# A change to a kernel

A Trainium2 kernel in raw Bass. Each change is traced through the code before it is run; then its result is given, and at the end why.

## The inputs

From the reference program:

~~~python
kernel_name = 'mk_conv_seq_d2_conv_nchw512_r2_3fd8e4'
~~~

The reference program's inputs, by name, type and shape:

~~~text
x: float32 [2, 256, 48, 48]
L0_conv_Wq: float32 [256, 256]
L0_conv_bq: float32 [256]
L0_conv_Wk: float32 [256, 256]
L0_conv_bk: float32 [256]
L0_conv_Wv: float32 [256, 256]
L0_conv_bv: float32 [256]
L0_conv_Wo: float32 [256, 256]
L0_conv_bo: float32 [256]
L0_conv_W1: float32 [1024, 256]
L0_conv_b1: float32 [1024]
L0_conv_g1: float32 [1024]
L0_conv_be1: float32 [1024]
L0_conv_W2: float32 [256, 1024]
L0_conv_b2: float32 [256]
L0_conv_g2: float32 [256]
L0_conv_be2: float32 [256]
L1_conv_g: float32 [1, 256, 1, 1]
L1_conv_w_qkv: float32 [768, 256]
L1_conv_w_out: float32 [256, 256]
L1_conv_b_out: float32 [256]
~~~

## The kernel

This version passes the check below. Parts that the changes do not touch are left out, as marked.

~~~python
from contextlib import ExitStack
import numpy as np
import concourse.bass as bass
from concourse import mybir
F32 = mybir.dt.float32
F32R = mybir.dt.float32r
I32 = mybir.dt.int32
ALU = mybir.AluOpType
ACT = mybir.ActivationFunctionType
AX = mybir.AxisListType
P = 128
B, C, N = 2, 256, 48 * 48
KC = C // P
HEADS, D = 8, 32
MLP = 1024
MT = MLP // P
TOPK = 64
BN_EPS = 1e-5
SCALE = float(D) ** -0.5
BANK = 512
PAIR = 2 * P
PAIRS = N // PAIR
MCH = N // P
PRE = 6
PCOLS = N // PRE
PM = PCOLS // P
HEAD_STEPS = B * HEADS
ALL_PAIRS = HEAD_STEPS * PAIRS
CHUNK = 36
CHUNKS = N // CHUNK
KEEP = 3
CAND = CHUNKS * KEEP + 8
ROUNDS = TOPK // 8
LOWEST = -3.0e38
STEEP = 2.0 ** 60
SCOLS = [(c, min(BANK, N - c)) for c in range(0, N, BANK)]
TGROUPS = [(m, min(4, MCH - m)) for m in range(0, MCH, 4)]
NTG = len(TGROUPS)
def cols(start, n):
    return slice(start, start + n) if isinstance(start, int) else bass.ds(start, n)
class Tally:
    semaphore = None
def wait_alone(engine, semaphore, value):
    engine.wait_ge(semaphore, value)
    engine.sem_inc(Tally.semaphore, 1)
def constants(nc, ctx):
    sb = lambda name, shape, dt=F32: ctx.enter_context(nc.sbuf_tensor(name, shape, dt))
    k = {
        "ident": sb("ident", [P, P]),
        "ones": sb("ones", [P, P]),
        "ones_r": sb("ones_r", [P, P], F32R),
# ... lines 52 to 55 left out
    made = ctx.enter_context(nc.semaphore("constants_made"))
    Tally.semaphore = ctx.enter_context(nc.semaphore("waits_alone"))
    with nc.Block() as block:
        @block.gpsimd
        def _(pool):
            pool.memset(k["ident"][:, :], 0.0).then_inc(made, 1)
            pool.wait_ge(made, 1)
            pool.affine_select(out=k["ident"][:, :], in_=k["ident"][:, :], compare_op=ALU.not_equal,
                               fill=1.0, base=0, pattern=[[-1, P]],
                               channel_multiplier=1).then_inc(made, 1)
        @block.vector
        def _(dve):
            dve.memset(k["ones"][:, :], 1.0)
            dve.memset(k["ones_r"][:, :].bitcast(F32), 1.0)
            for quadrant in range(4):
                rows = slice(D * quadrant, D * quadrant + D)
                dve.memset(k["k_low"][rows, :], float(quadrant >= 2))
                dve.memset(k["q_low"][rows, :], float(quadrant % 2))
            dve.wait_ge(made, 2)
            for quadrant in range(4):
                rows = slice(D * quadrant, D * quadrant + D)
                dve.tensor_copy(k["add_up"][rows, :], k["ident"][rows, rows])
    return k
def over_steps(engine, step):
    with engine.Fori(0, HEADS) as h:
        for b in range(B):
            head = h * B + b
            with engine.Fori(0, PRE // 2) as half:
                for r in range(2):
                    step(head * PAIRS + half * 2 + r, half * 2 + r, (b + r) % 2, h, b, head)
            for i in range(PRE, PAIRS):
                step(head * PAIRS + i, i, (b + i) % 2, h, b, head)
class BankUses:
    def __init__(self, av, before):
        self.plain, self.preparing, self.before = av + 1, av + 4, before
        self.head = PAIRS * self.plain + 3 * PRE
    def __call__(self, head, i):
        if isinstance(i, int) and i >= PRE:
            return head * self.head + self.before + PRE * self.preparing + (i - PRE) * self.plain
        return head * self.head + self.before + i * self.preparing
def load_projections(sync, w_s, drams, h, loaded):
    for t, w in zip(w_s, drams):
        for r in range(t.shape[2] // D):
            sync.dma_start(t[:, :, D * r:D * r + D], w[h]).then_inc(loaded, 16)
class Shared:
    def __init__(self, nc, ctx, cst, xs, name, ahead, uses):
        sb = lambda n, shape, dt=F32: ctx.enter_context(nc.sbuf_tensor(name + n, shape, dt))
        sem = lambda n: ctx.enter_context(nc.semaphore(name + n))
        self.cst, self.xs, self.uses = cst, xs, uses
        self.ahead = ahead
        self.wq_s, self.wk_s, self.wv_s = sb("wq", [P, KC, 4 * D]), sb("wk", [P, KC, 4 * D]), sb("wv", [P, KC, D])
        self.bq_s, self.bk_s, self.bv_s = sb("bq", [P, HEADS + 1]), sb("bk", [P, HEADS + 1]), sb("bv", [D, HEADS + 1])
        self.k_raw, self.k_part = sb("k_raw", [P, PCOLS]), sb("k_part", [P, PCOLS], F32R)
        self.q_raw, self.q_part = sb("q_raw", [P, PAIR]), sb("q_part", [P, PAIR], F32R)
        self.k_stack = [sb(f"k_stack{n}", [P, N], F32R) for n in range(2)]
        self.q_stack = [sb(f"q_stack{n}", [P, PAIR], F32R) for n in range(2)]
        self.v_cols = sb("v_cols", [D, PCOLS])
        self.o_head = [sb(f"o_head{n}", [D, N]) for n in range(2)]
        self.bank = ctx.enter_context(nc.psum_tensor(name + "bank", [P, BANK], F32))
        self.x_loaded, self.bias_loaded = sem("x_loaded"), sem("bias_loaded")
        self.wq_loaded, self.wkv_loaded = sem("wq_loaded"), sem("wkv_loaded")
        self.buffers_set = sem("buffers_set")
        self.bank_filled, self.bank_kept = sem("bank_filled"), sem("bank_kept")
        self.k_stack_ready, self.q_stack_ready = sem("k_stack_ready"), sem("q_stack_ready")
        self.o_ready, self.o_stored = sem("o_ready"), sem("o_stored")
        self.pool_order = sem("pool_order")
    def load_first(self, sync, w_q, w_k, w_v, biases):
        load_projections(sync, (self.wk_s, self.wv_s), (w_k, w_v), 0, self.wkv_loaded)
        load_projections(sync, (self.wq_s,), (w_q,), 0, self.wq_loaded)
        if biases:
            sync.wait_ge(self.buffers_set, 1)
            for t, src in zip((self.bq_s, self.bk_s, self.bv_s), biases):
                for r in range(t.shape[0] // D):
                    sync.dma_start(t[D * r:D * r + D, 0:HEADS],
                                   src).then_inc(self.bias_loaded, 16)
    def load_and_store(self, sync, w_q, w_k, w_v, ao, wait_written):
# ... lines 132 to 136 left out
        def per_head(h, h_next):
            sync.wait_ge(self.bank_filled, self.uses(h * B, PRE))
            load_projections(sync, (self.wk_s, self.wv_s), (w_k, w_v), h_next, self.wkv_loaded)
            store(h, 0)
            sync.wait_ge(self.bank_filled, self.uses(h * B + 1, PAIRS - self.ahead - 1) + 1)
            load_projections(sync, (self.wq_s,), (w_q,), h_next, self.wq_loaded)
            store(h, 1)
# ... lines 144 to 147 left out
    def bank_free(self, pe, use):
        if not (isinstance(use, int) and use == 0):
            wait_alone(pe, self.bank_kept, use)
    def project(self, pe, use, out, weights, b, col, n):
        self.bank_free(pe, use)
        for kc in range(KC):
            last = pe.matmul(out, weights[:, kc, :], self.xs[:, kc, b, cols(col, n)],
                             start=kc == 0, stop=kc == KC - 1)
        last.then_inc(self.bank_filled, 1)
    def project_q(self, pe, use, b, i):
        self.project(pe, use, self.bank[:, 0:PAIR], self.wq_s, b, i * PAIR, PAIR)
    def project_k(self, pe, use, b, c):
        self.project(pe, use, self.bank[:, 0:PCOLS], self.wk_s, b, c * PCOLS, PCOLS)
    def project_v(self, pe, use, b, c):
        self.project(pe, use, self.bank[0:D, 0:PCOLS], self.wv_s, b, c * PCOLS, PCOLS)
    def turn_v(self, pe, use):
        self.bank_free(pe, use)
        for m in range(PM):
            last = pe.transpose(self.bank[:, D * m:D * m + D], self.v_cols[:, P * m:P * m + P],
                                self.cst["ident"][0:D, 0:D])
        last.then_inc(self.bank_filled, 1)
    def keep(self, act, use, out, rows, n, bias):
        wait_alone(act, self.bank_filled, use + 1)
        act.activation(out, self.bank[0:rows, 0:n], ACT.Identity, bias=bias).then_inc(self.bank_kept, 1)
    def keep_q(self, act, use, h, pairs_before):
        if not (isinstance(pairs_before, int) and pairs_before == 0):
            act.wait_ge(self.q_stack_ready, pairs_before)
        self.keep(act, use, self.q_raw[:, :], P, PAIR, self.bq_s[:, cols(h, 1)])
    def keep_k(self, act, use, h, chunks_before):
        if not (isinstance(chunks_before, int) and chunks_before == 0):
            act.wait_ge(self.k_stack_ready, chunks_before)
        self.keep(act, use, self.k_raw[:, :], P, PCOLS, self.bk_s[:, cols(h, 1)])
    def keep_v(self, act, use, h):
        self.keep(act, use, self.v_cols[:, :], D, PCOLS, self.bv_s[:, cols(h, 1)])
    def split(self, pool, raw, low, part, out, order, done):
        pool.tensor_scalar(part, raw, 0.0, low[:, 0:1], ALU.add, ALU.mult).then_inc(self.pool_order, 1)
        pool.wait_ge(self.pool_order, order)
        pool.tensor_tensor(out, raw, part.bitcast(F32), ALU.subtract).then_inc(done, 1)
    def split_k(self, pool, use, b, c, order):
        wait_alone(pool, self.bank_kept, use + 1)
        self.split(pool, self.k_raw[:, :], self.cst["k_low"], self.k_part[:, :],
                   self.k_stack[b][:, cols(c * PCOLS, PCOLS)], order, self.k_stack_ready)
    def split_q(self, pool, use, parity, order):
        wait_alone(pool, self.bank_kept, use + 1)
        self.split(pool, self.q_raw[:, :], self.cst["q_low"], self.q_part[:, :],
                   self.q_stack[parity][:, :], order, self.q_stack_ready)
def attention_top(nc, cst, xs, x, w_q, w_k, w_v, b_q, b_k, b_v, ao):
    ctx = ExitStack()
    with ctx:
        sb = lambda name, shape, dt=F32: ctx.enter_context(nc.sbuf_tensor("a_" + name, shape, dt))
        sem = lambda name: ctx.enter_context(nc.semaphore("a_" + name))
        uses = BankUses(av=2, before=3 * PRE + 3)
        sh = Shared(nc, ctx, cst, xs, "a_", 3, uses)
        v_s = [sb(f"v{n}", [P, MCH, D]) for n in range(2)]
        scores = [sb(f"scores{n}", [P, N]) for n in range(4)]
        probs = [sb(f"probs{n}", [P, N]) for n in range(2)]
        probs_t = [sb(f"probs_t{n}", [P, MCH, P]) for n in range(2)]
        scratch = sb("scratch", [P, N])
        top8 = sb("top8", [P, 2, CHUNKS + 1, 8])
        cand = sb("cand", [P, 2, CAND])
        best = sb("best", [P, 2, TOPK])
        missed = sb("missed", [P, 2])
        flag, flag_t, flags = sb("flag", [P, D]), sb("flag_t", [P, D]), sb("flags", [1, P])
        any_missed = sb("any_missed", [1, 1], I32)
        steep_kth = [sb(f"steep_kth{n}", [P, 2]) for n in range(2)]
        minus_max = [sb(f"minus_max{n}", [P, 2]) for n in range(2)]
        above = sb("above", [P, 2])
        sums, one_by_sum = sb("sums", [P, 2]), sb("one_by_sum", [P, 2])
        diagonal = [sb(f"diagonal{n}", [P, P]) for n in range(2)]
        parts = sb("parts", [P, PAIR])
        ps_s = ctx.enter_context(nc.psum_tensor("a_ps_s", [P, 5 * BANK], F32))
        ps_t = [ctx.enter_context(nc.psum_tensor(f"a_ps_t{n}", [P, BANK], F32)) for n in range(2)]
        scores_done, scores_kept = sem("scores_done"), sem("scores_kept")
        kth_ready = sem("kth_ready")
        penalty_ready, masked_ready, probs_ready = sem("penalty_ready"), sem("masked_ready"), sem("probs_ready")
        turned, turned_kept = sem("turned"), sem("turned_kept")
        diagonal_ready = sem("diagonal_ready")
        tops_taken, dve_order = sem("tops_taken"), sem("dve_order")
        block = ctx.enter_context(nc.Block())
        @block.sync
        def _(sync):
            for b in range(B):
                for kc in range(KC):
                    sync.dma_start(xs[:, kc, b, :], x[b, kc * P:kc * P + P, :]).then_inc(sh.x_loaded, 16)
            sh.load_first(sync, w_q, w_k, w_v, (b_q, b_k, b_v))
            sh.load_and_store(sync, w_q, w_k, w_v, ao,
                              lambda head: sync.wait_ge(sh.bank_kept, uses(head, PAIRS)))
        @block.tensor
        def _(pe):
            def score(tile, u, parity, b, first=False):
                if not first:
                    pe.wait_ge(scores_kept, tile)
                for c, n in SCOLS:
                    last = pe.matmul(ps_s[:, c:c + n], sh.q_stack[parity][:, P * u:P * u + P],
                                     sh.k_stack[b][:, c:c + n], start=True, stop=True)
                last.then_inc(scores_done, 1)
            def turn(u, g):
                m0, n = TGROUPS[g]
                bank = ps_t[(NTG * u + g) % 2]
                for m in range(n):
                    last = pe.matmul(bank[:, P * m:P * m + P], probs[u][:, P * (m0 + m):P * (m0 + m) + P],
                                     diagonal[u][:, :], start=True, stop=True)
                last.then_inc(turned, 1)
            def weigh(tile, u, g, b):
                pe.wait_ge(turned_kept, tile * NTG + g + 1)
                m0, n = TGROUPS[g]
                for m in range(m0, m0 + n):
                    rows = slice(D * (m % 4), D * (m % 4) + D)
                    last = pe.matmul(sh.bank[rows, P * u:P * u + P], v_s[b][:, m, :], probs_t[u][:, m, :],
                                     start=m < 4, stop=m + 4 >= MCH)
                return last
            pe.wait_ge(sh.x_loaded, 16 * B * KC)
            pe.wait_ge(sh.wkv_loaded, 80)
            for c in range(PRE):
                sh.project_k(pe, 3 * c, 0, c)
                sh.project_v(pe, 3 * c + 1, 0, c)
                sh.turn_v(pe, 3 * c + 2)
            pe.wait_ge(sh.wq_loaded, 64)
            for n in range(3):
                sh.project_q(pe, 3 * PRE + n, 0, n)
            pe.wait_ge(sh.k_stack_ready, PRE)
            for n in range(2):
                pe.wait_ge(sh.q_stack_ready, n + 1)
                for u in range(2):
                    score(2 * n + u, u, n, 0, first=n + u == 0)
            pe.wait_ge(sh.q_stack_ready, 3)
            score(4, 0, 0, 0)
            def step(pair, i, parity, h, b, head):
                use = uses(head, i)
                tail = isinstance(i, int)
                if tail and i + 3 == PAIRS:
                    pe.wait_ge(sh.wq_loaded, 64 * (h + b + 1))
                if tail and i + 3 >= PAIRS:
                    sh.project_q(pe, use, 1 - b, i + 3 - PAIRS)
                else:
                    sh.project_q(pe, use, b, i + 3)
                if not tail:
                    pe.wait_ge(sh.wkv_loaded, 80 * (h + b + 1))
                    sh.project_k(pe, use + 1, 1 - b, i)
                    sh.project_v(pe, use + 2, 1 - b, i)
                    sh.turn_v(pe, use + 3)
                use = use + (1 if tail else 4)
                pe.wait_ge(diagonal_ready, 2 * pair + 1)
                turn(0, 0)
                turn(0, 1)
                score(2 * pair + 5, 1, parity, 1 - b if tail and i + 2 >= PAIRS else b)
                sh.bank_free(pe, use)
                for g in range(NTG):
                    weigh(2 * pair, 0, g, b)
                    if g + 2 < NTG:
                        turn(0, g + 2)
                    if g == 3:
                        if tail and i + 3 == PAIRS:
                            pe.wait_ge(sh.k_stack_ready, (head + 2) * PRE)
                        pe.wait_ge(sh.q_stack_ready, pair + 4)
                        score(2 * pair + 6, 0, 1 - parity, 1 - b if tail and i + 3 >= PAIRS else b)
                        pe.wait_ge(diagonal_ready, 2 * pair + 2)
                        turn(1, 0)
                turn(1, 1)
                for g in range(NTG):
                    last = weigh(2 * pair + 1, 1, g, b)
                    if g + 2 < NTG:
                        turn(1, g + 2)
                last.then_inc(sh.bank_filled, 1)
                sh.bank_free(pe, use + 1)
                pe.matmul(sh.bank[0:D, 0:PAIR], cst["add_up"][:, :], parts[:, :], start=True,
                          stop=True).then_inc(sh.bank_filled, 1)
            over_steps(pe, step)
        @block.scalar
        def _(act):
            def keep_turned_v(use, b, c):
                wait_alone(act, sh.bank_filled, use + 1)
                act.activation(v_s[b][:, cols(c * PM, PM), :],
                               sh.bank[:, 0:PM * D].rearrange("p (m d) -> p m d", d=D),
                               ACT.Copy).then_inc(sh.bank_kept, 1)
            def keep_scores(tile, n):
                act.wait_ge(scores_done, tile + 1)
                act.activation(scores[n][:, :], ps_s[:, 0:N], ACT.Copy).then_inc(scores_kept, 1)
            act.wait_ge(sh.bias_loaded, 16 * 9)
            for c in range(PRE):
                sh.keep_k(act, 3 * c, 0, c)
                sh.keep_v(act, 3 * c + 1, 0)
                keep_turned_v(3 * c + 2, 0, c)
            for n in range(3):
                sh.keep_q(act, 3 * PRE + n, 0, n)
            for n in range(4):
                keep_scores(n, n)
            def exponentials(tile, u, parity):
                act.wait_ge(masked_ready, tile + 1)
                act.activation(probs[u][:, :], probs[u][:, :], ACT.Exp, scale=SCALE,
                               bias=minus_max[parity][:, u:u + 1], accum_out=sums[:, u:u + 1]
                               ).then_inc(probs_ready, 1)
            def keep_turned(tile, u, g):
                m0, n = TGROUPS[g]
                act.wait_ge(turned, tile * NTG + g + 1)
                act.activation(probs_t[u][:, m0:m0 + n, :],
                               ps_t[(NTG * u + g) % 2][:, 0:n * P].rearrange("p (m q) -> p m q", q=P),
                               ACT.Copy).then_inc(turned_kept, 1)
            def penalty(u, parity):
                act.activation(probs[u][:, :], scores[2 * parity + u][:, :], ACT.Relu, scale=-STEEP,
                               bias=steep_kth[parity][:, u:u + 1]).then_inc(penalty_ready, 1)
            act.wait_ge(kth_ready, 1)
            for u in range(2):
                penalty(u, 0)
            def step(pair, i, parity, h, b, head):
                use = uses(head, i)
                tail = isinstance(i, int)
                sh.keep_q(act, use, h + b if tail and i + 3 >= PAIRS else h, pair + 3)
                if not tail:
                    sh.keep_k(act, use + 1, h + b, (head + 1) * PRE + i)
                exponentials(2 * pair, 0, parity)
                if not tail:
                    sh.keep_v(act, use + 2, h + b)
                keep_scores(2 * pair + 4, 2 * parity)
                if not tail:
                    keep_turned_v(use + 3, 1 - b, i)
                use = use + (1 if tail else 4)
                for g in range(2):
                    keep_turned(2 * pair, 0, g)
                exponentials(2 * pair + 1, 1, parity)
                keep_turned(2 * pair, 0, 2)
                keep_scores(2 * pair + 5, 2 * parity + 1)
                for g in range(3, NTG):
                    keep_turned(2 * pair, 0, g)
                for g in range(NTG):
                    keep_turned(2 * pair + 1, 1, g)
                    if g == 3:
                        act.wait_ge(kth_ready, pair + 2)
                        penalty(0, 1 - parity)
                penalty(1, 1 - parity)
                act.wait_ge(sh.bank_filled, use + 1)
                act.activation(parts[:, :], sh.bank[:, 0:PAIR], ACT.Copy).then_inc(sh.bank_kept, 1)
                wait_alone(act, sh.o_stored, 16 * (head + 1))
                wait_alone(act, sh.bank_filled, use + 2)
                act.activation(sh.o_head[b][:, cols(i * PAIR, PAIR)], sh.bank[0:D, 0:PAIR],
                               ACT.Copy).then_inc(sh.bank_kept, 1)
            over_steps(act, step)
        @block.gpsimd
        def _(pool):
            for c in range(PRE):
                sh.split_k(pool, 3 * c, 0, c, c + 1)
            for n in range(3):
                if n == 2:
                    pool.wait_ge(scores_done, 2)
                sh.split_q(pool, 3 * PRE + n, n % 2, PRE + n + 1)
            def step(pair, i, parity, h, b, head):
                use = uses(head, i)
                tail = isinstance(i, int)
                splits = PRE + 3 + head * (PAIRS + PRE) + (PRE + i if tail else i * 2)
                for u in range(2):
                    pool.wait_ge(penalty_ready, 2 * pair + u + 1)
                    pool.tensor_tensor(probs[u][:, :], scores[2 * parity + u][:, :], probs[u][:, :],
                                       ALU.subtract).then_inc(masked_ready, 1)
                pool.wait_ge(scores_done, 2 * pair + 4)
                sh.split_q(pool, use, 1 - parity, splits + 1)
                if not tail:
                    sh.split_k(pool, use + 1, 1 - b, i, splits + 2)
            over_steps(pool, step)
        @block.vector
        def _(dve):
# ... lines 408 to 419 left out
            def one_by_sums(pair, u):
                wait_alone(dve, probs_ready, 2 * pair + u + 1)
                return counted(dve.reciprocal(one_by_sum[:, u:u + 1], sums[:, u:u + 1]))
            def diagonals(u):
                dve.tensor_scalar(diagonal[u][:, :], cst["ident"][:, :], one_by_sum[:, u:u + 1], None,
                                  ALU.mult).then_inc(diagonal_ready, 1)
            def select(pair):
# ... lines 427 to 437 left out
                counted(dve.tensor_reduce(missed[:, :], top8[:, :, :, 7], AX.X, ALU.max))
                for r in range(ROUNDS):
                    found = [0, 0]
                    for u in range(2):
                        after(written[u])
                        found[u] = counted(dve.max(best[:, u, 8 * r:8 * r + 8], cand[:, u, :]))
                    if r < ROUNDS - 1:
                        for u in range(2):
                            after(found[u])
                            written[u] = counted(dve.match_replace(cand[:, u, :], best[:, u, 8 * r:8 * r + 8],
                                                                   cand[:, u, :], LOWEST))
                    if not (isinstance(pair, int) and pair == 0):
                        if r == 3:
                            summed = one_by_sums(pair - 1, 0)
                        if r == 4:
                            after(summed)
                            diagonals(0)
                        if r == 6:
                            summed = one_by_sums(pair - 1, 1)
                        if r == 7:
                            after(summed)
                            diagonals(1)
            def any_of(marks, stage):
                if stage == 0:
                    return dve.tensor_reduce(flag[:, 0:1], marks[:, :], AX.X, ALU.max)
                if stage == 1:
                    return dve.transpose(flag_t[:, :], flag[:, :])
# ... lines 465 to 469 left out
            def check(c):
                if c in (1, 3, 5, 7, 9):
                    dve.wait_ge(dve_order, at["n"])
                    if c == 1:
                        counted(dve.tensor_tensor(missed[:, :], missed[:, :], best[:, :, TOPK - 1], ALU.is_gt))
                    else:
                        counted(any_of(missed, (c - 3) // 2))
            def hand_on(pair, parity):
# ... lines 478 to 525 left out
def mlp(nc, cst, xs, ao, x1, w_o, b_o, w_1, b_1, g_1, be_1, w_2, b_2, g_2, be_2, g_rms):
    CW = BANK
    NCH = B * N // CW
    ctx = ExitStack()
    with ctx:
        sb = lambda name, shape, dt=F32: ctx.enter_context(nc.sbuf_tensor("m_" + name, shape, dt))
        sem = lambda name: ctx.enter_context(nc.semaphore("m_" + name))
# ... lines 533 to 543 left out
        ps_o = ctx.enter_context(nc.psum_tensor("m_ps_o", [P, KC, BANK], F32))
        ps_h = [ctx.enter_context(nc.psum_tensor(f"m_ps_h{n}", [P, BANK], F32)) for n in range(4)]
# ... lines 546 to 561 left out
        def _(sync):
            sync.dma_start(wo_s[:, :, :], w_o.rearrange("(k p) o -> p k o", p=P)).then_inc(first_ao_loaded, 16)
            for kc in range(KC):
                src = ao[kc * P:kc * P + P, :].rearrange("p (c n) -> p c n", n=CW)
                sync.dma_start(hid[:, 0, MT - KC + kc, :], src[:, 0, :]).then_inc(first_ao_loaded, 16)
            for kc in range(KC):
                src = ao[kc * P:kc * P + P, :].rearrange("p (c n) -> p c n", n=CW)
                sync.dma_start(hid[:, 1:NCH, MT - KC + kc, :], src[:, 1:NCH, :]).then_inc(ao_loaded, 16)
            sync.dma_start(w1_s, w_1.rearrange("(k p) o -> p k o", p=P)).then_inc(w1_loaded, 16)
            for name, src in (("b_o", b_o), ("b_1", b_1), ("g_1", g_1), ("be_1", be_1), ("b_2", b_2),
                              ("g_2", g_2), ("be_2", be_2), ("g_rms", g_rms)):
                sync.dma_start(vec[name][:, :], src).then_inc(vec_loaded, 16)
            sync.wait_ge(hid_done, NCH * MT)
            sync.dma_start(w2_s, w_2.rearrange("(k p) o -> p k o", p=P)).then_inc(w2_loaded, 16)
            sync.wait_ge(x1_ready, NCH)
            for kc in range(KC):
                sync.dma_start(x1[kc * P:kc * P + P, :].rearrange("p (c n) -> p c n", n=CW),
                               hid[:, :, kc, :]).then_inc(x1_stored, 16)
            sync.wait_ge(x1_stored, 16 * KC)
# ... lines 581 to 627 left out
        def _(act):
# ... lines 629 to 632 left out
            with act.Fori(0, NCH) as c:
                for mt in range(MT):
                    act.wait_ge(hid_done, c * MT + mt + 1)
                    act.activation(hid[:, c, mt, :], ps_h[mt % 4][:, :], ACT.Identity,
                                   bias=vec["b_1"][:, mt:mt + 1]).then_inc(hid_kept, 1)
            act.wait_ge(var1_ready, 1)
            act.activation(mean1[:, :, 1], mean1[:, :, 1], ACT.Sqrt).then_inc(dev1_ready, 1)
            act.wait_ge(bn1_ready, 1)
            def relu(c):
                for mt in range(MT):
                    act.activation(hid[:, c, mt, :], hid[:, c, mt, :], ACT.Relu, scale=scale1[:, mt:mt + 1],
                                   bias=shift1[:, mt:mt + 1]).then_inc(relu_done, 1)
            def keep_y(c):
                for oc in range(KC):
                    act.wait_ge(y_done, c * KC + KC)
                    act.activation(hid[:, c, oc, :], ps_o[:, oc, :], ACT.Identity,
                                   bias=vec["b_2"][:, oc:oc + 1]).then_inc(y_kept, 1)
            relu(0)
            with act.Fori(0, NCH - 1) as c:
# ... lines 652 to 669 left out
        def _(dve):
# ... lines 671 to 677 left out
            def hidden_stats(c):
                for mt in range(MT):
                    dve.wait_ge(hid_kept, c * MT + mt + 5)
                    last = dve.bn_stats(stats1[:, mt, cols(c * 6, 6)], hid[:, c, mt, :])
                return last
            def batchnorm(blocks, stats, mean, gamma, beta, scale, shift, var_ready, dev_ready, ready, order):
# ... lines 684 to 705 left out
            with dve.Fori(0, NCH) as c:
                for oc in range(KC):
                    dve.wait_ge(y_kept, c * KC + oc + 1 + KC)
                    dve.bn_stats(stats2[:, oc, cols(c * 6, 6)], hid[:, c, oc, :]).then_inc(xn_order, 1)
            dve.wait_ge(xn_order, NCH * KC)
            batchnorm(KC, stats2, mean2, vec["g_2"], vec["be_2"], scale2, shift2, var2_ready, dev2_ready,
                      bn2_ready, 5)
            with dve.Fori(0, NCH) as c:
                dve.wait_ge(y_scaled, c + 1)
                dve.tensor_tensor(hid[:, c, 0:KC, :], hid[:, c, 0:KC, :], xf[:, :, cols(c * CW, CW)],
                                  ALU.add).then_inc(x1_ready, 1)
            base = NCH * KC
            with dve.Fori(0, NCH) as c:
# ... lines 719 to 724 left out
                for kc in range(KC):
                    dve.scalar_tensor_tensor(xf[:, kc, cols(c * CW, CW)], hid[:, c, kc, :],
                                             vec["g_rms"][:, kc:kc + 1], norm, ALU.mult, ALU.mult)
            xn = xf[:, :, :]
            dve.drain()
            dve.tensor_scalar(xn, xn, float(C) ** 0.5, None, ALU.mult).then_inc(xn_ready, 1)
            dve.wait_ge(xn_ready, 1)
def attention_full(nc, cst, xs, w_q, w_k, w_v, ao):
    ctx = ExitStack()
    with ctx:
        sb = lambda name, shape, dt=F32: ctx.enter_context(nc.sbuf_tensor("b_" + name, shape, dt))
        sem = lambda name: ctx.enter_context(nc.semaphore("b_" + name))
        GROUPS, PER = MCH // 2, 2
        uses = BankUses(av=1, before=3 * PRE + 2)
        sh = Shared(nc, ctx, cst, xs, "b_", 2, uses)
        v_raw = sb("v_raw", [P, PM, D])
        v_stack = [sb(f"v_stack{n}", [P, MCH, 3 * D], F32R) for n in range(2)]
        expo = [sb(f"expo{n}", [P, MCH, PAIR]) for n in range(2)]
        high, low = sb("high", [P, MCH, PAIR], F32R), sb("low", [P, MCH, PAIR], F32R)
        row_max = sb("row_max", [P, 2])
        minus_max = [sb(f"minus_max{n}", [P, PAIR], F32R) for n in range(2)]
        av_high, av_low, av_sum = sb("av_high", [D, PAIR]), sb("av_low", [D, PAIR]), sb("av_sum", [D, PAIR])
        rden = sb("rden", [D, PAIR])
        ps_s = ctx.enter_context(nc.psum_tensor("b_ps_s", [P, 5 * BANK], F32))
        ps_t = [ctx.enter_context(nc.psum_tensor(f"b_ps_t{n}", [P, PER, PAIR], F32)) for n in range(2)]
        scores_done, max_ready, diagonal_ready = sem("scores_done"), sem("max_ready"), sem("diagonal_ready")
# ... lines 751 to 756 left out
        def _(sync):
            sh.load_first(sync, w_q, w_k, w_v, None)
            sh.load_and_store(sync, w_q, w_k, w_v, ao,
                              lambda head: sync.wait_ge(sh.o_ready, (head + 1) * PAIRS))
        @block.tensor
        def _(pe):
            def score(tile, u, parity, b, first=False):
                if not first:
                    pe.wait_ge(max_ready, tile)
                for c, n in SCOLS:
                    last = pe.matmul(ps_s[:, c:c + n], sh.q_stack[parity][:, P * u:P * u + P],
                                     sh.k_stack[b][:, c:c + n], start=True, stop=True)
                last.then_inc(scores_done, 1)
            def shifted(pair, g, parity, b):
                bank = ps_t[(parity + g) % 2]
                if g == 0:
                    pe.wait_ge(diagonal_ready, pair + 1)
                pe.wait_ge(expo_ready, pair * GROUPS + g + 1)
                for m in range(PER):
                    block_of_k = sh.k_stack[b][:, P * (PER * g + m):P * (PER * g + m) + P]
                    pe.matmul(bank[:, m, :], cst["ones_r"][:, :], minus_max[parity][:, :], start=True, stop=False)
                    last = pe.matmul(bank[:, m, :], block_of_k, sh.q_stack[parity][:, :], start=False, stop=True)
                last.then_inc(shifted_done, 1)
            def weigh(pair, g, b):
                pe.wait_ge(low_ready, pair * GROUPS + g + 1)
                for m in range(PER * g, PER * g + PER):
                    for part in (high, low):
                        last = pe.matmul(sh.bank[0:3 * D, 0:PAIR], v_stack[b][:, m, :], part[:, m, :],
                                         start=m == 0 and part is high, stop=m == MCH - 1 and part is low)
                return last
            pe.wait_ge(sh.wkv_loaded, 80)
            for c in range(PRE):
                sh.project_k(pe, 3 * c, 0, c)
                sh.project_v(pe, 3 * c + 1, 0, c)
                sh.turn_v(pe, 3 * c + 2)
            pe.wait_ge(sh.wq_loaded, 64)
            for n in range(2):
                sh.project_q(pe, 3 * PRE + n, 0, n)
            pe.wait_ge(sh.k_stack_ready, PRE)
            pe.wait_ge(sh.q_stack_ready, 1)
# ... lines 797 to 800 left out
            def step(pair, i, parity, h, b, head):
                use = uses(head, i)
                tail = isinstance(i, int)
                last_step = tail and i == PAIRS - 1
                next_b = 1 - b if last_step else b
                if tail and i + 2 == PAIRS:
                    pe.wait_ge(sh.wq_loaded, 64 * (h + b + 1))
                if tail and i + 2 >= PAIRS:
                    sh.project_q(pe, use, 1 - b, i + 2 - PAIRS)
                else:
                    sh.project_q(pe, use, b, i + 2)
                shifted(pair, 2, parity, b)
                if last_step:
                    pe.wait_ge(sh.k_stack_ready, (head + 2) * PRE)
                pe.wait_ge(sh.q_stack_ready, pair + 2)
                score(2 * pair + 2, 0, 1 - parity, next_b)
                shifted(pair, 3, parity, b)
                if not tail:
                    pe.wait_ge(sh.wkv_loaded, 80 * (h + b + 1))
                    sh.project_k(pe, use + 1, 1 - b, i)
                shifted(pair, 4, parity, b)
                if not tail:
                    sh.project_v(pe, use + 2, 1 - b, i)
                shifted(pair, 5, parity, b)
                if not tail:
                    sh.turn_v(pe, use + 3)
                score(2 * pair + 3, 1, 1 - parity, next_b)
                sh.bank_free(pe, use + 1 if tail else use + 4)
                pe.wait_ge(v_split, (head + 1) * PRE)
                weigh(pair, 0, b)
                for g in range(6, GROUPS):
                    shifted(pair, g, parity, b)
                    weigh(pair, 2 * g - 11, b)
                    weigh(pair, 2 * g - 10, b)
                for g in range(2):
                    shifted(pair + 1, g, 1 - parity, next_b)
                weigh(pair, 7, b)
                weigh(pair, 8, b).then_inc(sh.bank_filled, 1)
            over_steps(pe, step)
        @block.scalar
        def _(act):
            act.sem_inc(expo_ready, 2)
            def keep_turned_v(use, b, c):
                wait_alone(act, sh.bank_filled, use + 1)
                turned = sh.bank[:, 0:PM * D].rearrange("p (m d) -> p m d", d=D)
                act.activation(v_stack[b][:, cols(c * PM, PM), 0:D], turned, ACT.Copy)
                act.activation(v_raw[:, :, :], turned, ACT.Copy).then_inc(sh.bank_kept, 1)
            def exponentials(pair, g, parity):
                act.wait_ge(shifted_done, pair * GROUPS + g + 1)
                act.activation(expo[parity][:, PER * g:PER * g + PER, :], ps_t[(parity + g) % 2][:, :, :],
                               ACT.Exp, scale=SCALE).then_inc(expo_ready, 1)
            act.wait_ge(sh.buffers_set, 1)
            for c in range(PRE):
                sh.keep_k(act, 3 * c, 0, c)
                sh.keep_v(act, 3 * c + 1, 0)
                if c:
                    act.wait_ge(v_split, c)
                keep_turned_v(3 * c + 2, 0, c)
            for n in range(2):
                sh.keep_q(act, 3 * PRE + n, 0, n)
            for g in range(2):
                exponentials(0, g, 0)
            def step(pair, i, parity, h, b, head):
                use = uses(head, i)
                tail = isinstance(i, int)
                sh.keep_q(act, use, h + b if tail and i + 2 >= PAIRS else h, pair + 2)
                exponentials(pair, 2, parity)
                exponentials(pair, 3, parity)
                if not tail:
                    sh.keep_k(act, use + 1, h + b, (head + 1) * PRE + i)
                exponentials(pair, 4, parity)
                if not tail:
                    sh.keep_v(act, use + 2, h + b)
                exponentials(pair, 5, parity)
                if not tail:
                    act.wait_ge(v_split, (head + 1) * PRE + i)
                    keep_turned_v(use + 3, 1 - b, i)
                for g in range(6, GROUPS):
                    exponentials(pair, g, parity)
                for g in range(2):
                    exponentials(pair + 1, g, 1 - parity)
                act.wait_ge(sh.o_ready, pair)
                act.wait_ge(sh.bank_filled, (use + 1 if tail else use + 4) + 1)
                for n, t in enumerate((av_high, av_low, av_sum)):
                    last = act.activation(t[:, :], sh.bank[D * n:D * n + D, 0:PAIR], ACT.Copy)
                last.then_inc(sh.bank_kept, 1)
            over_steps(act, step)
        @block.gpsimd
        def _(pool):
            def split_v(use, b, c):
                wait_alone(pool, sh.bank_kept, use + 1)
                v_high = v_stack[b][:, cols(c * PM, PM), 0:D]
                pool.tensor_tensor(v_stack[b][:, cols(c * PM, PM), D:2 * D], v_raw[:, :, :],
                                   v_high.bitcast(F32), ALU.subtract).then_inc(v_split, 1)
            def low_part(pair, g, parity):
                pool.wait_ge(high_ready, pair * GROUPS + g + 1)
                blocks = slice(PER * g, PER * g + PER)
                pool.tensor_tensor(low[:, blocks, :], expo[parity][:, blocks, :], high[:, blocks, :].bitcast(F32),
                                   ALU.subtract).then_inc(low_ready, 1)
            for c in range(PRE):
                sh.split_k(pool, 3 * c, 0, c, c + 1)
                split_v(3 * c + 2, 0, c)
            for n in range(2):
                sh.split_q(pool, 3 * PRE + n, n, PRE + n + 1)
            def step(pair, i, parity, h, b, head):
                use = uses(head, i)
                tail = isinstance(i, int)
                order = PRE + 2 + head * (2 * PAIRS + PRE) + (PRE + i * 2 if tail else i * 3)
                for g in range(4):
                    low_part(pair, g, parity)
                if not tail:
                    sh.split_k(pool, use + 1, 1 - b, i, order + 1)
                for g in range(4, 6):
                    low_part(pair, g, parity)
                if not tail:
                    split_v(use + 3, 1 - b, i)
                    order = order + 1
                for g in range(6, GROUPS):
                    low_part(pair, g, parity)
                pool.wait_ge(shifted_done, pair * GROUPS + GROUPS)
                sh.split_q(pool, use, parity, order + 1)
                pool.wait_ge(rden_ready, pair + 1)
                pool.tensor_tensor(av_high[:, :], av_high[:, :], av_low[:, :], ALU.add).then_inc(sh.pool_order, 1)
                pool.wait_ge(sh.pool_order, order + 2)
                pool.wait_ge(sh.o_stored, 16 * (head + 1))
                pool.tensor_tensor(sh.o_head[b][:, cols(i * PAIR, PAIR)], av_high[:, :], rden[:, :],
                                   ALU.mult).then_inc(sh.o_ready, 1)
            over_steps(pool, step)
        @block.vector
        def _(dve):
            def high_part(pair, g, parity):
                dve.wait_ge(expo_ready, pair * GROUPS + g + 3)
                blocks = slice(PER * g, PER * g + PER)
                dve.tensor_copy(high[:, blocks, :], expo[parity][:, blocks, :]).then_inc(high_ready, 1)
            def maximum(tile, u):
                dve.wait_ge(scores_done, tile + 1)
                dve.tensor_reduce(row_max[:, u:u + 1], ps_s[:, 0:N], AX.X, ALU.max).then_inc(max_ready, 1)
            def diagonals(pair, parity):
                dve.wait_ge(max_ready, 2 * pair + 2)
                for u in range(2):
                    last = dve.tensor_scalar(minus_max[parity][:, P * u:P * u + P], cst["ident"][:, :],
                                             row_max[:, u:u + 1], -1.0, ALU.mult, ALU.mult)
                last.then_inc(diagonal_ready, 1)
            for t in (sh.bq_s, sh.bk_s, sh.bv_s):
                dve.memset(t[:, :], 0.0)
            for t in v_stack:
                last = dve.memset(t[:, :, 2 * D:3 * D].bitcast(F32), 1.0)
            last.then_inc(sh.buffers_set, 1)
            for u in range(2):
                maximum(u, u)
            diagonals(0, 0)
            def step(pair, i, parity, h, b, head):
                use = uses(head, i)
                tail = isinstance(i, int)
                dve.wait_ge(sh.bank_filled, use)
                for g in range(3):
                    high_part(pair, g, parity)
                maximum(2 * pair + 2, 0)
                for g in range(3, 6):
                    high_part(pair, g, parity)
                maximum(2 * pair + 3, 1)
                diagonals(pair + 1, 1 - parity)
                for g in range(6, GROUPS):
                    high_part(pair, g, parity)
                dve.wait_ge(sh.bank_kept, (use + 1 if tail else use + 4) + 1)
                dve.reciprocal(rden[:, :], av_sum[:, :]).then_inc(rden_ready, 1)
            over_steps(dve, step)
def output(nc, xs, ao, x1, w_out, b_out, out):
    CW = N // PRE
    CHB = N // CW
    ctx = ExitStack()
    with ctx:
        sb = lambda name, shape, dt=F32: ctx.enter_context(nc.sbuf_tensor("o_" + name, shape, dt))
        sem = lambda name: ctx.enter_context(nc.semaphore("o_" + name))
        w, bias = sb("w", [P, KC, C]), sb("bias", [P, KC])
        a, y = sb("a", [P, KC, B * N]), sb("y", [P, KC, B * N])
        ps = ctx.enter_context(nc.psum_tensor("o_ps", [P, KC, BANK], F32))
# ... lines 978 to 981 left out
        def _(sync):
            sync.dma_start(w[:, :, :], w_out.rearrange("(k p) o -> p k o", p=P)).then_inc(w_loaded, 16)
            sync.dma_start(bias[:, :], b_out).then_inc(w_loaded, 16)
            for b in range(B):
                for kc in range(KC):
                    for t, src in ((a, ao), (y, x1)):
                        sync.dma_start(t[:, kc, b * N:b * N + N],
                                       src[kc * P:kc * P + P, b * N:b * N + N]).then_inc(a_loaded[b], 16)
            for b in range(B):
                with sync.Fori(0, CHB) as c:
                    sync.wait_ge(added, c + b * CHB + 1)
                    sync.dma_start(out[b].rearrange("(k p) n -> p k n", p=P)[:, :, cols(c * CW, CW)],
                                   y[:, :, cols(c * CW + b * N, CW)]).then_inc(stored, 16)
            sync.wait_ge(stored, 16 * B * CHB)
        @block.tensor
        def _(pe):
            pe.wait_ge(w_loaded, 32)
            for b in range(B):
                pe.wait_ge(a_loaded[b], 64)
                with pe.Fori(0, CHB) as c:
                    pe.wait_ge(added, c + b * CHB)
                    for oc in range(KC):
                        for kc in range(KC):
                            last = pe.matmul(ps[:, oc, 0:CW], w[:, kc, P * oc:P * oc + P],
                                             a[:, kc, cols(c * CW + b * N, CW)], start=kc == 0, stop=kc == KC - 1)
                    last.then_inc(proj_done, 1)
        @block.vector
        def _(dve):
            dve.wait_ge(w_loaded, 32)
            for b in range(B):
                dve.wait_ge(a_loaded[b], 64)
                with dve.Fori(0, CHB) as c:
                    dve.wait_ge(proj_done, c + b * CHB + 1)
                    for oc in range(KC):
                        y_c = y[:, oc, cols(c * CW + b * N, CW)]
                        last = dve.scalar_tensor_tensor(y_c, ps[:, oc, 0:CW], bias[:, oc:oc + 1], y_c,
                                                        ALU.add, ALU.add)
                    last.then_inc(added, 1)
def build(nc, t, out, stop=None):
    ao0 = nc.dram_tensor("ao0", [C, B * N], F32).ap()
    x1 = nc.dram_tensor("x1", [C, B * N], F32).ap()
    ao1 = nc.dram_tensor("ao1", [C, B * N], F32).ap()
    ctx = ExitStack()
    with ctx:
        xs = ctx.enter_context(nc.sbuf_tensor("xs", [P, KC, B, N], F32))
        cst = constants(nc, ctx)
# ... lines 1028 to 1036 left out
def kernel(**inputs):
# ... lines 1038 to 1058 left out
    t = {name: nc.dram_tensor(name, v.shape, F32, kind="ExternalInput").ap() for name, v in arrays.items()}
    out = nc.dram_tensor("out", [B, C, N], F32, kind="ExternalOutput").ap()
# ... lines 1061 to 1064 left out
~~~

## The check

Each version is built for the chip and then run in the instruction-level simulator with its race detector on. The run must end, and the outputs must be finite and agree with the reference within bounds. A version can fail by a data race, a semaphore race, a deadlock, NaN or inf, wrong values, a read of memory that it has not written, or a refusal by the build. The simulator fills memory that was never written with NaN and refuses most reads of bytes that still belong to an earlier tile. The race detector takes semaphore waits and drains, with what follows from them, as order. Queue order serves between TensorE's matmuls and transposes, except in the row-tile case below; on another engine it does not order a compute instruction's write after an earlier compute instruction's read, whatever the distance. It also counts as data races, when nothing orders them, two engines on one PSUM bank and 32-partition quadrant, reads included; two matmuls from different row tiles of one tiling mode into one bank and quadrant; and two Pool instructions in which different Q7 cores both read or both write the same 16 partitions, the cores being counted from each operand's start partition. A wait on an engine's compute instruction covers its earlier compute instructions. Most reads of SBUF or PSUM bytes last written under another tensor's name are refused, padding included.

## Change 1, to the kernel above

~~~diff
--- before.py
+++ after.py
@@ -86,9 +86,9 @@
             for i in range(PRE, PAIRS):
                 step(head * PAIRS + i, i, (b + i) % 2, h, b, head)
 class BankUses:
-    def __init__(self, av, before):
-        self.plain, self.preparing, self.before = av + 1, av + 4, before
-        self.head = PAIRS * self.plain + 3 * PRE
+    def __init__(self, plain, preparing, before):
+        self.plain, self.preparing, self.before = plain, preparing, before
+        self.head = PRE * preparing + (PAIRS - PRE) * plain
     def __call__(self, head, i):
         if isinstance(i, int) and i >= PRE:
             return head * self.head + self.before + PRE * self.preparing + (i - PRE) * self.plain
@@ -196,7 +196,7 @@
     with ctx:
         sb = lambda name, shape, dt=F32: ctx.enter_context(nc.sbuf_tensor("a_" + name, shape, dt))
         sem = lambda name: ctx.enter_context(nc.semaphore("a_" + name))
-        uses = BankUses(av=2, before=3 * PRE + 3)
+        uses = BankUses(plain=3, preparing=4, before=PRE + 3)
         sh = Shared(nc, ctx, cst, xs, "a_", 3, uses)
         v_s = [sb(f"v{n}", [P, MCH, D]) for n in range(2)]
         scores = [sb(f"scores{n}", [P, N]) for n in range(4)]
@@ -222,6 +222,8 @@
         penalty_ready, masked_ready, probs_ready = sem("penalty_ready"), sem("masked_ready"), sem("probs_ready")
         turned, turned_kept = sem("turned"), sem("turned_kept")
         diagonal_ready = sem("diagonal_ready")
+        v_projected, v_cols_kept, v_turned, v_kept = (sem("v_projected"), sem("v_cols_kept"), sem("v_turned"),
+                                                      sem("v_kept"))
         tops_taken, dve_order = sem("tops_taken"), sem("dve_order")
         block = ctx.enter_context(nc.Block())
         @block.sync
@@ -257,14 +259,26 @@
                                      start=m < 4, stop=m + 4 >= MCH)
                 return last
             pe.wait_ge(sh.x_loaded, 16 * B * KC)
+            def project_v(b, c):
+                for kc in range(KC):
+                    last = pe.matmul(ps_t[0][0:D, 0:PCOLS], sh.wv_s[:, kc, :], xs[:, kc, b, cols(c * PCOLS, PCOLS)],
+                                     start=kc == 0, stop=kc == KC - 1)
+                last.then_inc(v_projected, 1)
+            def turn_v(n):
+                wait_alone(pe, v_cols_kept, n + 1)
+                for m in range(PM):
+                    last = pe.transpose(ps_t[1][:, D * m:D * m + D], sh.v_cols[:, P * m:P * m + P],
+                                        cst["ident"][0:D, 0:D])
+                last.then_inc(v_turned, 1)
             pe.wait_ge(sh.wkv_loaded, 80)
             for c in range(PRE):
-                sh.project_k(pe, 3 * c, 0, c)
-                sh.project_v(pe, 3 * c + 1, 0, c)
-                sh.turn_v(pe, 3 * c + 2)
+                project_v(0, c)
+                sh.project_k(pe, c, 0, c)
+                turn_v(c)
+                pe.wait_ge(v_kept, c + 1)
             pe.wait_ge(sh.wq_loaded, 64)
             for n in range(3):
-                sh.project_q(pe, 3 * PRE + n, 0, n)
+                sh.project_q(pe, PRE + n, 0, n)
             pe.wait_ge(sh.k_stack_ready, PRE)
             for n in range(2):
                 pe.wait_ge(sh.q_stack_ready, n + 1)
@@ -282,15 +296,18 @@
                 else:
                     sh.project_q(pe, use, b, i + 3)
                 if not tail:
-                    pe.wait_ge(sh.wkv_loaded, 80 * (h + b + 1))
+                    chunk = (head + 1) * PRE + i
+                    wait_alone(pe, sh.wkv_loaded, 80 * (h + b + 1))
+                    project_v(1 - b, i)
                     sh.project_k(pe, use + 1, 1 - b, i)
-                    sh.project_v(pe, use + 2, 1 - b, i)
-                    sh.turn_v(pe, use + 3)
-                use = use + (1 if tail else 4)
+                    turn_v(chunk)
+                use = use + (1 if tail else 2)
+                score(2 * pair + 5, 1, parity, 1 - b if tail and i + 2 >= PAIRS else b)
                 pe.wait_ge(diagonal_ready, 2 * pair + 1)
                 turn(0, 0)
+                if not tail:
+                    pe.wait_ge(v_kept, chunk + 1)
                 turn(0, 1)
-                score(2 * pair + 5, 1, parity, 1 - b if tail and i + 2 >= PAIRS else b)
                 sh.bank_free(pe, use)
                 for g in range(NTG):
                     weigh(2 * pair, 0, g, b)
@@ -315,21 +332,25 @@
             over_steps(pe, step)
         @block.scalar
         def _(act):
-            def keep_turned_v(use, b, c):
-                wait_alone(act, sh.bank_filled, use + 1)
+            def keep_v_cols(h, n):
+                wait_alone(act, v_projected, n + 1)
+                act.activation(sh.v_cols[:, :], ps_t[0][0:D, 0:PCOLS], ACT.Identity,
+                               bias=sh.bv_s[:, cols(h, 1)]).then_inc(v_cols_kept, 1)
+            def keep_v(b, c, n):
+                wait_alone(act, v_turned, n + 1)
                 act.activation(v_s[b][:, cols(c * PM, PM), :],
-                               sh.bank[:, 0:PM * D].rearrange("p (m d) -> p m d", d=D),
-                               ACT.Copy).then_inc(sh.bank_kept, 1)
+                               ps_t[1][:, 0:PM * D].rearrange("p (m d) -> p m d", d=D),
+                               ACT.Copy).then_inc(v_kept, 1)
             def keep_scores(tile, n):
                 act.wait_ge(scores_done, tile + 1)
                 act.activation(scores[n][:, :], ps_s[:, 0:N], ACT.Copy).then_inc(scores_kept, 1)
             act.wait_ge(sh.bias_loaded, 16 * 9)
             for c in range(PRE):
-                sh.keep_k(act, 3 * c, 0, c)
-                sh.keep_v(act, 3 * c + 1, 0)
-                keep_turned_v(3 * c + 2, 0, c)
+                keep_v_cols(0, c)
+                sh.keep_k(act, c, 0, c)
+                keep_v(0, c, c)
             for n in range(3):
-                sh.keep_q(act, 3 * PRE + n, 0, n)
+                sh.keep_q(act, PRE + n, 0, n)
             for n in range(4):
                 keep_scores(n, n)
             def exponentials(tile, u, parity):
@@ -353,19 +374,18 @@
                 use = uses(head, i)
                 tail = isinstance(i, int)
                 sh.keep_q(act, use, h + b if tail and i + 3 >= PAIRS else h, pair + 3)
-                if not tail:
-                    sh.keep_k(act, use + 1, h + b, (head + 1) * PRE + i)
+                chunk = (head + 1) * PRE + i
+                if not tail:
+                    keep_v_cols(h + b, chunk)
                 exponentials(2 * pair, 0, parity)
-                if not tail:
-                    sh.keep_v(act, use + 2, h + b)
                 keep_scores(2 * pair + 4, 2 * parity)
                 if not tail:
-                    keep_turned_v(use + 3, 1 - b, i)
-                use = use + (1 if tail else 4)
-                for g in range(2):
+                    sh.keep_k(act, use + 1, h + b, chunk)
+                    keep_v(1 - b, i, chunk)
+                use = use + (1 if tail else 2)
+                exponentials(2 * pair + 1, 1, parity)
+                for g in range(3):
                     keep_turned(2 * pair, 0, g)
-                exponentials(2 * pair + 1, 1, parity)
-                keep_turned(2 * pair, 0, 2)
                 keep_scores(2 * pair + 5, 2 * parity + 1)
                 for g in range(3, NTG):
                     keep_turned(2 * pair, 0, g)
@@ -385,11 +405,11 @@
         @block.gpsimd
         def _(pool):
             for c in range(PRE):
-                sh.split_k(pool, 3 * c, 0, c, c + 1)
+                sh.split_k(pool, c, 0, c, c + 1)
             for n in range(3):
                 if n == 2:
                     pool.wait_ge(scores_done, 2)
-                sh.split_q(pool, 3 * PRE + n, n % 2, PRE + n + 1)
+                sh.split_q(pool, PRE + n, n % 2, PRE + n + 1)
             def step(pair, i, parity, h, b, head):
                 use = uses(head, i)
                 tail = isinstance(i, int)
@@ -447,9 +467,9 @@
                             written[u] = counted(dve.match_replace(cand[:, u, :], best[:, u, 8 * r:8 * r + 8],
                                                                    cand[:, u, :], LOWEST))
                     if not (isinstance(pair, int) and pair == 0):
-                        if r == 3:
+                        if r == 4:
                             summed = one_by_sums(pair - 1, 0)
-                        if r == 4:
+                        if r == 5:
                             after(summed)
                             diagonals(0)
                         if r == 6:
@@ -735,7 +755,7 @@
         sb = lambda name, shape, dt=F32: ctx.enter_context(nc.sbuf_tensor("b_" + name, shape, dt))
         sem = lambda name: ctx.enter_context(nc.semaphore("b_" + name))
         GROUPS, PER = MCH // 2, 2
-        uses = BankUses(av=1, before=3 * PRE + 2)
+        uses = BankUses(plain=2, preparing=5, before=3 * PRE + 2)
         sh = Shared(nc, ctx, cst, xs, "b_", 2, uses)
         v_raw = sb("v_raw", [P, PM, D])
         v_stack = [sb(f"v_stack{n}", [P, MCH, 3 * D], F32R) for n in range(2)]
~~~

### Trace

1. The hunks in order.
 - `BankUses` takes `plain, preparing, before`; `self.head` is computed from them.
 - The top attention has `plain=3, preparing=4, before=PRE + 3`.
 - Four semaphores are new: `v_projected`, `v_cols_kept`, `v_turned`, `v_kept`.
 - PE gets local `project_v` (into `ps_t[0]`) and `turn_v` (into `ps_t[1]`). The prelude is renumbered. In `step`, V leaves `sh.bank` and `score(2 * pair + 5, ...)` moves before the `diagonal_ready` wait.
 - ScalarE gets `keep_v_cols` and `keep_v`. `keep_k` moves after `keep_scores`, and the second `exponentials` moves before the first three `keep_turned`.
 - Pool's prelude use numbers become `c` and `PRE + n`.
 - On DVE, the first sum's reciprocal goes from r=3 to r=4 and its diagonal from r=4 to r=5.
 - The full attention has `plain=2, preparing=5`.

2. Bank counts. PRE=6 and PAIRS=9. The prelude uses `sh.bank` for 6 k and 3 q projections: 9 = `before`. A preparing step uses it for q, k, weighted sum and `add_up`: 4. A tail step uses q, weighted sum and `add_up`: 3. A head is 6*4+3*3=33. Head 0, step 0 starts at 9: q=9, k=10, then `use + 2`=11 and 12; step 1 starts at 13. Step 6 starts at 33, then 36 and 39; head 1 starts at 42=33+9. ScalarE's `use + (1 if tail else 2)` gives the same 11, and it waits for `bank_filled` 12 and 13. The full attention formerly had plain 2, preparing 5 and head 9*2+18=36; now 6*5+3*2=36. The numbers agree.

3. Does any other user of `uses` lose its cover? `per_head` reloads wk and wv after `bank_filled >= uses(h * B, PRE)`, which for h=0 is 9+24=33. The 33rd fill is the `add_up` matmul of step 5, after that step's `project_v` on PE. Matmuls complete in program order (the Trainium skill's TensorE page), so the last read of `wv_s` is covered even though it no longer counts itself. The wq reload waits for `uses(1, 5)+1`=63, the q projection of pair 8. The store's `uses(head, PAIRS)` is the next head's start. Parts of `load_and_store` are left out, and those shown agree.

4. Prelude of the V chain. At c=0, PE fills `ps_t[0][0:32, 0:384]` and makes `v_projected` 1. ScalarE waits for 1, writes `v_cols` and makes `v_cols_kept` 1. PE does `project_k` (use 0) and `turn_v(0)` waits for 1, fills `ps_t[1][:, 0:96]` and makes `v_turned` 1. ScalarE keeps k, then waits for 1 and makes `v_kept` 1. PE waits for it and goes to c=1. At c=5 all reach 6. ScalarE's keep_k waits for `bank_filled` c+1, issued by PE before `turn_v`, so there is no cycle. Pool's `split_k(pool, c, ...)` waits for `bank_kept` c+1, and keep_k waits for `k_stack_ready` c before rewriting `k_raw`.

5. Loop numbers. Head 0, i=0 gives chunk 6, and both engines wait for 7. Head 0, i=5 gives 11, and head 1, i=0 gives 12: contiguous. Head 15, i=5 gives 101, value 102. Each semaphore has one incrementing engine, so no second increment can meet a wait.

6. Is `ps_t[0]` free when `project_v` writes it in a step? NTG=5. Tile u=1 uses bank `(5 + g) % 2`: groups 1 and 3 in bank 0; 0, 2 and 4 in bank 1. The previous step's `weigh(2 * pair + 1, 1, 4, b)` waited for `turned_kept` of all five groups, so both banks have been read. Before step 0 it is `v_kept` 6 and the chain behind it.

7. Inside a preparing step, `turn(0, 0)` overwrites `ps_t[0]` while ScalarE might still read it. `turn_v(chunk)` had waited on `v_cols_kept`, incremented by that very read, and precedes it on PE. `turn(0, 1)` overwrites `ps_t[1]`, read by `keep_v`; `pe.wait_ge(v_kept, chunk + 1)` stands between. No two engines meet in a bank.

8. `v_cols` rewritten by chunk n+1: its reader `turn_v(n)` is before `project_v(n + 1)` on PE, and `v_projected` n+2 covers it. `v_s[1 - b]` is rewritten only after `v_turned`, later on PE than the other head's last `weigh`. Its new readers in the next head follow PE's own `v_kept` wait. Both hazards are covered.

9. Operands: 384 fp32 columns fit one bank. The weights span 128 partitions and 32 columns. The transpose has K=32 from partition 0, fp32 into fp32, as in the old helper. A transpose's bit clearing touches only `ps_t[1]`, where each turn is a single `start=True` matmul and nothing accumulates. `turn_v` and the K=128 turns are also separated by `turned_kept` and `v_kept`, so row tiles never overlap there. Rows written, 0:32 and 0:128, are exactly those ScalarE reads.

10. Score moved forward. Tile 2*pair+5 waits for `scores_kept` 2*pair+5, given by `keep_scores(2 * pair + 4, ...)`. For pair 0 that is 5: four in the prelude and one after `exponentials(0, 0, parity)`. That exponential needs `masked_ready` 1, from Pool after `penalty_ready` 1; none needs this step's diagonal. ScalarE's preceding `keep_v_cols` needs only `project_v`, ahead of the score. The q stack was waited for in the previous step (`pair + 4` there), and Pool rewrites only `q_stack[1 - parity]` after `scores_done` 2*pair+4, both its tiles.

11. `keep_k` now comes later: can Pool and ScalarE block each other? Pool does both subtractions before `split_q` and `split_k`. ScalarE's second exponential waits only for `masked_ready` 2*pair+2. That needs `penalty_ready` 2*pair+2, issued at the end of the previous ScalarE step. PE's `bank_free(use)` for the weighted sum needs keep_k, which needs the k projection already issued. ScalarE's `keep_turned(2 * pair, 0, 2)` needs `turn(0, 2)`, after weigh 0, which needs group 0 kept: earlier in ScalarE's order. `keep_scores(2 * pair + 5, ...)` then precedes group 3, and PE's g=3 score wants exactly that. The order closes without a cycle.

12. Does the earlier second exponential race? It writes `probs[1]` and `sums[:, 1:2]`. The old `probs[1]` was read by turns whose `turned` values ScalarE consumed in the previous step. The old sum was read by DVE in `select(pair)` at r=6. The path to the new write is kth, penalty, Pool, `masked_ready`, provided the kth increment follows selection; `hand_on` is left out and its place is unchanged. `keep_scores(2 * pair + 5, 2 * parity + 1)` still follows the `masked_ready` wait covering Pool's read of that buffer.

13. DVE shift. At r=4 `summed` is recorded and at r=5 `after(summed)` precedes `diagonals(0)`. r=6 then overwrites the name only after use. The number of `counted` calls is unchanged. Rewriting `one_by_sum[:, 0:1]` waits for probabilities of a step that ScalarE entered after consuming turns made with the old diagonal, so the earlier read and the old `diagonal[0]` are covered. For u=1 the exponential is earlier than before but still follows all turns of the previous step. PE waits for `diagonal_ready` 1 then 2, in the issued order. `counted`, `select` and `pair_step` are partly left out.

14. Weighing. Riskiest is the reuse of `ps_t[1]` by `turn(0, 1)` after V's transposes, closed by `pe.wait_ge(v_kept, chunk + 1)`; `ps_t[0]` is closed by `wait_alone(pe, v_cols_kept, n + 1)`. Counts, weight reloads and the reordered ScalarE queue all agree. The forecast is a pass, with the remaining doubt in the unseen DVE lines.

Verdict before the run: it passes the check (chance of passing: 90 in 100).

### Result

The version passed the check.

## Why change 1 passed

A near version deadlocked:

~~~text
DeadlockException: Deadlock detected!
simulate(): machine quiescent with 5 timeline(s) still parked — deadlock:
  Core 0: PE waits for ACT, ACT waits for PE.
  The program has branches, so an instruction said to be still to come may never run.
  Core 0: PE is stuck at I-1218 (EventSemaphore, just before kernel.py:154): a_bank_kept (Sem108) is 42 and must be >= 54. ACT I-2212 (Activation, kernel.py:171) adds 1 on each pass of its loop, and ACT is stuck in that loop at I-2752; 33 more instructions would add to it.
[cut]
~~~

From that version to this one:

~~~diff
--- before.py
+++ after.py
@@ -89,5 +89,5 @@
     def __init__(self, plain, preparing, before):
         self.plain, self.preparing, self.before = plain, preparing, before
-        self.head = PAIRS * self.plain + 3 * PRE
+        self.head = PRE * preparing + (PAIRS - PRE) * plain
     def __call__(self, head, i):
         if isinstance(i, int) and i >= PRE:
~~~

The easiest place to break was the numbering of `sh.bank` uses from one head to the next. With V moved to `ps_t`, a preparing step of the top attention uses the bank 4 times and a tail step 3 times. A head is therefore 6*4 + 3*3 = 33 uses, which `self.head = PRE * preparing + (PAIRS - PRE) * plain` gives. With `before` = 9, head 1 starts at use 42.

The near version kept `PAIRS * self.plain + 3 * PRE`, which is 27 + 18 = 45. That was right while a preparing step took 6 uses. Now it puts head 1 at 45 + 9 = 54, although only 42 uses exist by then. The message shows exactly this: `a_bank_kept` "is 42 and must be >= 54". That is likely the `bank_free` of head 1's first `project_q`. ScalarE likely waits in `keep_q` for the matching fill, 55, so neither engine moves. The full attention gives 36 by either formula.

The rule comes from the code: in `bank_free`, the wait computed from a use number must equal the number of uses before it. The moved V traffic has its own order: `turn_v` waits on `v_cols_kept` before `turn(0, 0)`, and `pe.wait_ge(v_kept, chunk + 1)` stands before `turn(0, 1)`.

The trace in hindsight. The forecast was right. Step 2 decided it: it counted 33 uses in a head and placed head 1 at 42, the value at which the near version's semaphore stopped. It also checked that the full attention stays at 36. Steps 6, 7 and 8 give the lines that order `ps_t`, `v_cols` and `v_s`. Steps 12 and 13 leaned on the left-out parts of `hand_on`, `counted`, `select` and `pair_step`, and step 3 on those of `load_and_store`. The pass settles these doubts for the check, though it shows nothing about the chip, which was not run.

To carry over. When work moves off a shared buffer whose waits use computed use numbers, recount the uses per step and per head, and compare the first number of the second head with the increments actually made by then.
